# A change to a kernel

A Trainium2 kernel in raw Bass. Each change is traced through the code before it is run; then its result is given, and at the end why.

## The inputs

From the reference program:

~~~python
kernel_name = 'mk_seq_preln_d1_jaxref_r8_88c9b0'
~~~

The reference program's inputs, by name, type and shape:

~~~text
L0_attn_x: float32 [2, 512, 256]
L0_attn_W_qkv: float32 [6144, 256]
L0_attn_conv_w: float32 [6144, 4]
L0_attn_W_ab: float32 [32, 256]
L0_attn_b_ab: float32 [32]
L0_attn_W_g: float32 [2048, 256]
L0_attn_W_o: float32 [256, 2048]
L0_ffn_Wr: float32 [256, 12]
L0_ffn_br: float32 [12]
L0_ffn_w1: float32 [12, 256, 640]
L0_ffn_b1: float32 [12, 640]
L0_ffn_w2: float32 [12, 640, 256]
L0_ffn_b2: float32 [12, 256]
L0_ffn_Wp1: float32 [256, 128]
L0_ffn_bp1: float32 [128]
L0_ffn_Wp2: float32 [128, 1]
L0_ffn_bp2: float32 [1]
~~~

## The kernel

This version passes the check below. Parts that the changes do not touch are left out, as marked.

~~~python
from contextlib import ExitStack
import numpy as np
import concourse.bass as bass
# ... lines 4 to 9 stand in the diff
P = 128
B, SEQ, D = 2, 512, 256
TOK = B * SEQ
NT = TOK // P
NC = SEQ // P
KD = D // P
HEADS = 16
TAPS = 4
HG = 2
GROUPS = HEADS // HG
M = HG * NT
BLK = 32
NB = P // BLK
E, TOPK, I = 12, 3, 640
KI = I // P
LN_EPS = 1e-5
NORM_EPS2 = 1e-24
STREAMS = HG * B
# ... lines 28 to 33 left out
def block_kernel(nc, x, wqkvg, convw, wab, bab, wo, wr, br, w1, b1, w2, b2, wp1, bp1, wp2, bp2, out):
    with ExitStack() as ctx:
        def sb(name, shape, dt=F32):
            return ctx.enter_context(nc.sbuf_tensor(name, shape, dt))
        def sem(name):
            return ctx.enter_context(nc.semaphore(name))
        bank = [ctx.enter_context(nc.psum_tensor(f"bank{i}", [P, 512], F32)) for i in range(8)]
        decay_dram = nc.dram_tensor("decay_rows", [HEADS, TOK], F32).ap()
        chunk_decay_dram = nc.dram_tensor("chunk_decay_rows", [HEADS, NT], F32).ap()
        lower_dram = nc.dram_tensor("lower_blocks", [NB, M, BLK, BLK], F32).ap()
        invT_dram = nc.dram_tensor("inverse_blocks_t", [NB, M, BLK, BLK], F32).ap()
        inv_dram = nc.dram_tensor("inverse_blocks", [NB, M, BLK, BLK], F32).ap()
        resid = sb("resid", [P, NT, D])
        normedT = sb("normedT", [P, KD, TOK])
        ident = sb("ident", [P, P])
        ones = sb("ones", [P, P])
        stats = sb("stats", [P, NT, 6])
# ... lines 51 to 130 stand in the diff
            step(s)
# ... lines 132 to 138 stand in the diff
                                            ALU.subtract, ALU.mult)
            return s
        def wait_alone(eng, what, value):
            value = eng.to_reg(value)
            eng.wait_ge(consts, 9)
            eng.wait_ge(what, value)
        w_in = [sem("w_in_head0"), sem("w_in_head1")]
        decay_in = [sem("decay_in_b0"), sem("decay_in_b1")]
# ... lines 147 to 163 left out
        inverted = sem("inverted")
        inverse_t = sem("inverse_t")
        inv_out, inv_in = sem("inv_out"), sem("inv_in")
        merge_mm = sem("merge_mm")
        merge_v, merge_s = sem("merge_v"), sem("merge_s")
        ks_done, rhs_done, y_done, y_copied = sem("ks_done"), sem("rhs_done"), sem("y_done"), sem("y_copied")
        gain_done, inner_done, inner_scaled = sem("gain_done"), sem("inner_done"), sem("inner_scaled")
        o_done, state_done = sem("o_done"), sem("state_done")
# ... lines 172 to 181 stand in the diff
        ab_ready, ab_z, ab_exp, ab_sig = sem("ab_ready"), sem("ab_z"), sem("ab_exp"), sem("ab_sig")
        rows_ready, rows_sb, decay_cols, chunk_in = sem("rows_ready"), sem("rows_sb"), sem("decay_cols"), sem("chunk_in")
        dram_rows, decay_sb = sem("dram_rows"), sem("decay_sb")
        step1 = sem("step1")
        with nc.Block() as block:
            @block.sync
            def _(sp):
                sp.dma_start(resid[:, :, :], x.rearrange("(n p) d -> p n d", p=P)).then_inc(in_x, 16)
                sp.dma_start(wab_sb[:, :, :], wab).then_inc(in_small, 16)
                sp.dma_start(bab_sb[:, :], bab.partition_broadcast(P)).then_inc(in_small, 16)
# ... lines 192 to 195 left out
                sp.dma_start(chunk_decay[:, :, :], chunk_decay_dram.partition_broadcast(P)).then_inc(chunk_in, 16)
                sp.wait_ge(chunk_in, 16)
            @block.gpsimd
            def _(pool):
# ... lines 200 to 202 left out
                nc.gpsimd.memset(half[:, :], 0.5).then_inc(consts, 1)
                nc.gpsimd.memset(conv_far[:, :, :], 0.0).then_inc(consts, 1)
                nc.gpsimd.memset(invT[:, :, :], 0.0).then_inc(consts, 1)
                nc.gpsimd.memset(inv_low[:, :, :], 0.0).then_inc(consts, 1)
# ... lines 207 to 212 left out
            @block.vector
            def _(dve):
                count = [0]
                def step(ins):
                    count[0] += 1
                    ins.then_inc(step1, 1)
                    dve.wait_ge(step1, count[0])
# ... lines 220 to 226 stand in the diff
                dve.wait_ge(ab_ready, 1)
                dve.wait_ge(in_small, 32)
                nc.vector.tensor_tensor(alpha_beta[:, :, :], bank[4][:, 0:NT * 32].rearrange("p (n h) -> p n h", n=NT),
                                        bab_sb[:, :].unsqueeze(1).to_broadcast([P, NT, 32]), ALU.add).then_inc(ab_z, 1)
                dve.wait_ge(ab_exp, 1)
                step(nc.vector.tensor_scalar(alpha_beta[:, :, :], alpha_beta[:, :, :], 1.0, None, ALU.add))
                nc.vector.reciprocal(alpha_beta[:, :, :], alpha_beta[:, :, :]).then_inc(ab_sig, 1)
                dve.wait_ge(rows_ready, 1)
                for k in range(2):
                    s = nc.vector.tensor_copy(alpha_rows[:, k * 512:(k + 1) * 512], bank[5 + k][0:HEADS, :])
# ... lines 237 to 244 left out
                nc.vector.tensor_tensor_scan(decay_rows, reset_rows, impulse_rows, 0.0, ALU.mult, ALU.add).then_inc(rows_sb, 1)
# ... lines 246 to 253 left out
            def _(act):
                act.wait_ge(consts, 9)
                act.wait_ge(var_ready, 1)
                nc.scalar.activation(rstd[:, :].unsqueeze(2), mean_var[:, :, 1:2], ACT.Sqrt, bias=eps_col[:, :]).then_inc(std_ready, 1)
                act.wait_ge(ab_z, 1)
                nc.scalar.activation(alpha_beta[:, :, :], alpha_beta[:, :, :], ACT.Exp, scale=-1.0).then_inc(ab_exp, 1)
            @block.tensor
            def _(pe):
                pe.wait_ge(consts, 9)
                pe.wait_ge(normed_ready, 1)
                for k in range(KD):
                    for n in range(NT):
                        b_no = 2 * k + n // 4
# ... lines 267 to 290 left out
        def until(eng, what, per, g, k, alone=False):
            if isinstance(g, int) and g * per + k <= 0:
                return
            (wait_alone if alone else type(eng).wait_ge)(eng, what, g * per + (k + 1))
        def tokens(b, c=None):
            return slice(b * SEQ, (b + 1) * SEQ) if c is None else slice(b * SEQ + c * P, b * SEQ + (c + 1) * P)
# ... lines 297 to 302 left out
        with nc.Block() as block:
            @block.sync
            def _(sp):
                def load_w(g, hh):
                    sp.dma_start(w_sb[:, hh, :, :, :], wqkvg[bass.ds(g * HG + hh, 1)].squeeze(0)).then_inc(w_in[hh], 16)
                    sp.dma_start(cw_sb[:, hh, :, :], convw[bass.ds(g * HG + hh, 1)].squeeze(0)).then_inc(w_in[hh], 16)
# ... lines 309 to 311 left out
                def during_front(g, last, sub_g, back_g):
# ... lines 313 to 328 left out
                    sp.wait_ge(blocks_out, g * (16 * NB) + 16 * NB)
# ... lines 330 to 344 left out
                def load_wo(g, par):
                    until(sp, wo_added, 4, g, 0)
                    sp.dma_start(wo_sb[:, par, :, :], wo[bass.ds(g * HG, HG)].rearrange("h e d -> e h d")).then_inc(wo_in, 16)
# ... lines 348 to 365 left out
            def _(pe):
# ... lines 367 to 458 left out
                def back(g, par):
# ... lines 460 to 464 left out
                    for i in range(SLOTS + 3):
# ... lines 466 to 471 left out
                        if 1 <= i <= SLOTS:
# ... lines 473 to 484 left out
                            nc.tensor.matmul(bank[j % 3][:, 0:P], invT[:, m, :], rhs, start=True, stop=True).then_inc(y_done, 1)
# ... lines 486 to 510 left out
                    for n in range(NT):
# ... lines 512 to 514 left out
                        if n % 2:
                            s.then_inc(wo_done, 1)
# ... lines 517 to 530 left out
            def _(act):
                def turn_inverse(g):
                    until(act, inverted, 1, g, 1)
                    nc.scalar.copy(sub_in, sub_inv.rearrange("p a b -> p b a")).then_inc(inverse_t, 1)
                def front(g, par, sub_g):
                    def outer_taps(u):
# ... lines 537 to 545 left out
                        nc.scalar.activation(conv[:, u % 2, :], bank[typ][:, :], ACT.Copy,
                                             scale=cw_sb[:, hh, typ, 3:4]).then_inc(far_done, 1)
                        until(act, near_done, 3 * PAIRS, g, max(u - 1, 0))
                        nc.scalar.activation(conv_far[:, u % 2, 3:512], bank[typ][:, 0:509], ACT.Copy,
                                             scale=cw_sb[:, hh, typ, 0:1]).then_inc(far_done, 1)
                    def silu(u):
# ... lines 552 to 556 left out
                        dst = (qT[:, par, hh, tokens(b)], kT[:, par, hh, tokens(b)], vT[:, p % 2, :])[typ]
                        nc.scalar.activation(dst, conv[:, u % 2, :], ACT.Silu).then_inc(silu_done, 1)
                        if typ == 2:
                            until(act, proj_done, 4 * PAIRS, g, 4 * p + 4)
                            nc.scalar.activation(gated[:, par, hh, tokens(b)], bank[3][:, :], ACT.Silu).then_inc(silu_done, 1)
# ... lines 562 to 578 left out
                def merge(g):
                    until(act, merge_mm, 8, g, 2)
                    nc.scalar.mul(cross[96:128, :, 0:32], blocks_of(bank[2][96:128, :], 32), -1.0).then_inc(merge_s, 1)
                    until(act, merge_mm, 8, g, 3)
                    nc.scalar.copy(inv64[32:64, :, 0:32], blocks_of(bank[6][32:64, :], 32)).then_inc(merge_s, 1)
                    until(act, merge_mm, 8, g, 6)
                    nc.scalar.mul(cross[64:128, 8:16, :], blocks_of(bank[5][64:128, :], 64), -1.0).then_inc(merge_s, 1)
                    until(act, merge_mm, 8, g, 8)
                    nc.scalar.copy(invT[0:64, 8:16, 64:128], blocks_of(bank[0][0:64, :], 64)).then_inc(merge_s, 1)
                def back(g, par):
                    def inner(i):
# ... lines 590 to 592 left out
                        nc.scalar.activation(o_sb[:, i % 2, :], bank[3 + i % 2][:, 0:P], ACT.Copy,
                                             scale=qk_scales[:, par, hh, b * NC + c, 1:2]).then_inc(inner_scaled, 1)
                    for i in range(SLOTS + 1):
                        if i < SLOTS:
                            until(act, y_done, SLOTS, g, i + 1)
                            until(act, inner_done, SLOTS, g, max(i - 1, 0))
                            nc.scalar.copy(y_sb[:, i % 2, :], bank[i % 3][:, 0:P]).then_inc(y_copied, 1)
# ... lines 600 to 615 left out
            def _(pool):
                def front(g, par):
                    def add_outer(u):
                        until(pool, far_done, 6 * PAIRS, g, 2 * u + 2)
                        nc.gpsimd.tensor_tensor(conv[:, u % 2, :], conv[:, u % 2, :], conv_far[:, u % 2, :],
                                                ALU.add).then_inc(near_done, 1)
                    def square(p):
                        hh, b = divmod(p, B)
                        for qk, src in enumerate((qT, kT)):
# ... lines 625 to 627 left out
                            nc.gpsimd.tensor_tensor(squares[:, qk, :], s, s, ALU.mult).then_inc(squared, 1)
                    def roots(p):
                        until(pool, sums_read, PAIRS, g, p + 1)
                        until(pool, post_v, PAIRS, g, p)
                        nc.gpsimd.tensor_tensor(norms[:, 1, :], norms[:, 0, :], half[:, :], ALU.pow).then_inc(rooted, 1)
                    def impulse(p):
# ... lines 634 to 636 left out
                        nc.gpsimd.tensor_tensor(decayed[:, :, :], ident[:, :].unsqueeze(1).to_broadcast([P, NC, P]),
                                                qk_scales[:, par, hh, b * NC:(b + 1) * NC, 3:4].to_broadcast([P, NC, P]),
                                                ALU.mult).then_inc(impulses, 1)
# ... lines 640 to 655 left out
                    nc.gpsimd.memset(sub_inv.rearrange("p a b -> p (a b)")[:, 0:BLK * BLK:BLK + 1], 1.0).then_inc(cleared, 1)
# ... lines 657 to 662 left out
            def _(dve):
                def substitute(g, k):
                    s, part = divmod(k, 2)
# ... lines 666 to 678 left out
                    ins.then_inc(*((sub_step, 1) if k < SUB_STEPS - 1 else (inverted, 1)))
                def front(g, par, sub_g):
                    count = [0]
                    def step(ins):
                        count[0] += 1
                        ins.then_inc(front_step, 1)
                        until(dve, front_step, FRONT_STEPS, g, count[0])
                    def inner_taps(u):
# ... lines 687 to 692 left out
                        nc.vector.scalar_tensor_tensor(conv[:, u % 2, 2:512], bank[typ][:, 0:510],
                                                       cw_sb[:, hh, typ, 1:2], conv[:, u % 2, 2:512],
                                                       ALU.mult, ALU.add).then_inc(conv_done, 1)
                    def scales(p):
# ... lines 697 to 699 left out
                        nc.vector.tensor_scalar(norms[:, 0, :], bank[4][:, 0:8], NORM_EPS2, None, ALU.max).then_inc(sums_read, 1)
                        until(dve, sums_read, PAIRS, g, p + 1)
                        step(nc.vector.reciprocal(sc[:, :, 3:4], norms[:, 0, NC:2 * NC].unsqueeze(2)))
                        nc.vector.tensor_tensor(sc[:, :, 3:4], sc[:, :, 3:4],
                                                alpha_beta[:, b * NC:(b + 1) * NC, bass.ds(g * HG + (HEADS + hh), 1)],
                                                ALU.mult).then_inc(scaled, 1)
# ... lines 706 to 712 left out
                    def chunk_mats(p):
                        hh, b = divmod(p, B)
                        until(dve, impulses, PAIRS, g, p + 1)
                        dve.wait_ge(decay_in[b], g * (16 * HG) + 16 * (hh + 1))
                        step(nc.vector.tensor_tensor_scan(decayed[:, :, :].rearrange("p c t -> p (c t)"), decay_bc[:, b, :],
                                                          decayed[:, :, :].rearrange("p c t -> p (c t)"), 0.0, ALU.mult, ALU.add))
                        for c2 in range(2):
                            until(dve, products, 2 * PAIRS, g, 2 * p + c2 + 1)
                            m = hh * NT + b * NC + 2 * c2
                            nc.vector.tensor_tensor(masks[:, par, m:m + 2, :, :],
                                                    bank[6 + c2][:, :].rearrange("p (c a t) -> p c a t", c=2, a=2),
                                                    decayed[:, 2 * c2:2 * c2 + 2, :].unsqueeze(2).to_broadcast([P, 2, 2, P]),
                                                    ALU.mult).then_inc(post_m, 1)
                        until(dve, turned_k, PAIRS, g, p + 1)
                        nc.vector.tensor_tensor(vk[:, par, 1, hh, b * NC:(b + 1) * NC, :],
                                                bank[4][:, :].rearrange("p (c e) -> p c e", c=NC),
                                                decayed[:, :, P - 1:P].to_broadcast([P, NC, P]), ALU.mult).then_inc(post_k, 1)
# ... lines 730 to 751 left out
                def merge(g):
                    until(dve, merge_mm, 8, g, 1)
                    nc.vector.tensor_scalar(cross[32:64, :, 0:32], blocks_of(bank[0][32:64, :], 32), -1.0, None, ALU.mult).then_inc(merge_v, 1)
                    until(dve, merge_mm, 8, g, 3)
                    nc.vector.tensor_copy(invT[0:32, :, 32:64], blocks_of(bank[4][0:32, :], 32)).then_inc(merge_v, 1)
                    until(dve, merge_mm, 8, g, 4)
                    nc.vector.tensor_copy(invT[64:96, :, 96:128], blocks_of(bank[1][64:96, :], 32)).then_inc(merge_v, 1)
                    until(dve, merge_mm, 8, g, 5)
                    nc.vector.tensor_scalar(cross[64:128, 0:8, :], blocks_of(bank[3][64:128, :], 64), -1.0, None, ALU.mult).then_inc(merge_v, 1)
                    until(dve, merge_mm, 8, g, 7)
                    nc.vector.tensor_copy(invT[0:64, 0:8, 64:128], blocks_of(bank[7][0:64, :], 64)).then_inc(merge_v, 1)
                def back(g, par, sub_g):
                    def right_side(i):
# ... lines 765 to 768 left out
                        nc.vector.scalar_tensor_tensor(rhs_sb[:, i % 2, :], bank[i % 3][:, 0:P],
                                                       neg_decay[:, n, bass.ds(g * HG + hh, 1)], vk[:, par, 0, hh, n, :],
                                                       ALU.mult, ALU.add).then_inc(rhs_done, 1)
                    def gain(i):
                        c, s_no, hh, b, m = slot(i)
                        until(dve, gain_done, KS_SLOTS, g, i + 1)
                        if c == 0:
                            nc.vector.tensor_copy(state[:, s_no, :], bank[5][:, 0:P]).then_inc(state_done, 1)
                        else:
                            nc.vector.scalar_tensor_tensor(state[:, s_no, :], state[:, s_no, :],
                                                           chunk_decay[:, bass.ds(g * HG + hh, 1), b * NC + c], bank[5][:, 0:P],
                                                           ALU.mult, ALU.add).then_inc(state_done, 1)
                    def outputs(i):
                        c, s_no, hh, b, m = slot(i)
                        until(dve, inner_scaled, SLOTS, g, i + 1)
                        nc.vector.scalar_tensor_tensor(o_sb[:, i % 2, :], bank[3 + i % 2][:, P:2 * P],
                                                       qk_scales[:, par, hh, b * NC + c, 2:3], o_sb[:, i % 2, :],
                                                       ALU.mult, ALU.add).then_inc(o_done, 1)
                    def gate(c):
                        until(dve, o_turned, SLOTS, g, 4 * c + 4)
                        v = gated[:, par, :, :].rearrange("p h (b t) -> p h b t", b=B)[:, :, :, c * P:(c + 1) * P]
                        nc.vector.tensor_tensor(v, v, bank[6 + c % 2][:, :].rearrange("p (h b t) -> p h b t", h=HG, b=B),
                                                ALU.mult).then_inc(o_gated, 1)
# ... lines 792 to 803 left out
                    for q in range(4):
# ... lines 805 to 808 left out
                        nc.vector.tensor_tensor(resid[:, 2 * q:2 * q + 2, :], resid[:, 2 * q:2 * q + 2, :],
                                                bank[q][:, :].rearrange("p (n d) -> p n d", n=2), ALU.add).then_inc(wo_added, 1)
# ... lines 811 to 813 left out
                with dve.Fori(0, GROUPS // 2 - 1) as it:
                    for half_no in range(2):
                        g = it * 2 + half_no
                        front(g + 1, 1 - half_no, g)
                        merge(g)
                        back(g, half_no, g + 1)
                front(LAST, 1, LAST - 1)
                merge(LAST - 1)
                back(LAST - 1, 0, LAST)
                for k in range(SUB_STEPS - SUB_FRONT, SUB_STEPS):
# ... lines 824 to 884 stand in the diff
                pe.wait_ge(turned_sb3, 4)
                pe.wait_ge(e_small, 128)
                for n in range(NT):
                    for k in range(KD):
# ... lines 889 to 894 stand in the diff
                for n in range(NT):
                    s = nc.tensor.transpose(bank[6 + n // 4][0:E, (n % 4) * P:(n % 4 + 1) * P], token_w[:, n, :], ident[:, :])
# ... lines 897 to 925 stand in the diff
                            s = nc.tensor.matmul(bank[0][:, k * B + b:k * B + b + 1], acc[:, b * NC + c, k * P:(k + 1) * P], ones[:, 0:1],
                                                 start=c == 0, stop=c == NC - 1)
                s.then_inc(pool_mm, 1)
                pe.wait_ge(pool_sb, 1)
                for k in range(KD):
                    s = nc.tensor.matmul(bank[1][:, 0:B], wp1_sb[:, k, :], pooled[:, k * B:(k + 1) * B], start=k == 0, stop=k == KD - 1)
                s.then_inc(hid_mm, 1)
                pe.wait_ge(hid_sb, 1)
                nc.tensor.matmul(bank[2][:, 0:B], wp2_bc, hidden, start=True, stop=True).then_inc(phi_mm, 1)
# ... lines 935 to 950 stand in the diff
                step(nc.vector.tensor_tensor(logits, bank[4][:, 0:NT * E].rearrange("p (n e) -> p n e", n=NT),
                                             br_sb.unsqueeze(1).to_broadcast([P, NT, E]), ALU.add))
                step(nc.vector.tensor_reduce(row_max, logits, AX.X, ALU.max))
                nc.vector.tensor_tensor(logits, logits, row_max.unsqueeze(2).to_broadcast([P, NT, E]), ALU.subtract).then_inc(shifted, 1)
                dve.wait_ge(exped, 1)
                step(nc.vector.tensor_reduce(row_sum, probs, AX.X, ALU.add))
                step(nc.vector.reciprocal(row_inv, row_sum))
                step(nc.vector.tensor_tensor(probs, probs, row_inv.unsqueeze(2).to_broadcast([P, NT, E]), ALU.mult))
                for n in range(NT):
                    s = nc.vector.max(top8[:, n, :], probs[:, n, :])
                step(s)
                for n in range(NT):
                    s = nc.vector.max_index(top_idx[:, n, :], top8[:, n, :], probs[:, n, :])
                step(s)
                nc.vector.tensor_copy(top_no, top_idx[:, :, :])
                nc.vector.tensor_tensor(top_w, top8[:, :, 0:TOPK], top8[:, :, 0:1].to_broadcast([P, NT, TOPK]), ALU.subtract).then_inc(top_shift, 1)
                dve.wait_ge(top_exp, 1)
                step(nc.vector.tensor_reduce(top_sum, top_w, AX.X, ALU.add))
                step(nc.vector.reciprocal(top_sum, top_sum))
                step(nc.vector.tensor_tensor(top_w, top_w, top_sum.unsqueeze(2).to_broadcast([P, NT, TOPK]), ALU.mult))
                dve.wait_ge(expert_no_ready, 1)
                for k in range(TOPK):
                    one = pick_one if k else picked[:, :, 0:E]
                    step(nc.vector.tensor_tensor(one, expert_no.unsqueeze(1).to_broadcast([P, NT, E]),
                                                 top_no[:, :, k:k + 1].to_broadcast([P, NT, E]), ALU.is_equal))
                    if k:
                        step(nc.vector.tensor_tensor(picked[:, :, 0:E], picked[:, :, 0:E], pick_one, ALU.add))
                        step(nc.vector.tensor_tensor(pick_one, pick_one, top_w[:, :, k:k + 1].to_broadcast([P, NT, E]), ALU.mult))
                        step(nc.vector.tensor_tensor(picked[:, :, E:2 * E], picked[:, :, E:2 * E], pick_one, ALU.add))
# ... lines 980 to 985 stand in the diff
                step(nc.vector.tensor_tensor(expert_w[:, E:2 * E], bank[5][:, E:2 * E], expert_w[:, 0:E], ALU.mult))
                nc.vector.tensor_tensor(token_w, picked[:, :, 0:E], expert_w[:, E:2 * E].unsqueeze(1).to_broadcast([P, NT, E]),
                                        ALU.mult).then_inc(weights_ready, 1)
                dve.wait_ge(wT_ready, 1)
                for k in range(2):
                    s = nc.vector.tensor_copy(token_wT[0:E, k * 512:(k + 1) * 512], bank[6 + k][0:E, :])
# ... lines 992 to 1008 stand in the diff
                nc.vector.tensor_scalar(hidden, bank[1][:, 0:B], bp1_sb, 0.0, ALU.add, ALU.max).then_inc(hid_sb, 1)
                dve.wait_ge(phi_mm, 1)
                nc.vector.tensor_scalar(phi, bank[2][:, 0:B], bp2_sb, None, ALU.add).then_inc(phi_z, 1)
                dve.wait_ge(phi_exp, 1)
                step(nc.vector.tensor_scalar(phi, phi, 1.0, None, ALU.add))
                step(nc.vector.reciprocal(phi, phi))
                step(nc.vector.tensor_scalar(phi, phi, 0.7, -0.8, ALU.is_gt, ALU.mult))
                step(nc.vector.tensor_scalar(phi, phi, 1.0, None, ALU.add))
                for n in range(NT):
                    nc.vector.scalar_tensor_tensor(resid[:, n, :], acc[:, n, :], phi[:, n // NC:n // NC + 1], resid[:, n, :],
                                                   ALU.mult, ALU.add).then_inc(final, 1)
# ... lines 1020 to 1056 left out
~~~

## The check

Each version is built for the chip and then run in the instruction-level simulator with its race detector on. The run must end, and the outputs must be finite and agree with the reference within bounds. A version can fail by a data race, a semaphore race, a deadlock, NaN or inf, wrong values, a read of memory that it has not written, or a refusal by the build. The simulator fills memory that was never written with NaN and refuses most reads of bytes that still belong to an earlier tile.

## Change 1, to the kernel above

~~~diff
--- before.py
+++ after.py
@@ -4,6 +4,7 @@
 from concourse import mybir
 F32 = mybir.dt.float32
 U32 = mybir.dt.uint32
+F32R = mybir.dt.float32r
 ALU = mybir.AluOpType
 ACT = mybir.ActivationFunctionType
 AX = mybir.AxisListType
@@ -51,80 +52,53 @@
         mean_var = sb("mean_var", [P, NT, 2])
         rstd = sb("rstd", [P, NT])
         eps_col = sb("eps_col", [P, 1])
-        wab_sb = sb("wab_sb", [P, KD, 2 * HEADS])
-        bab_sb = sb("bab_sb", [P, 2 * HEADS])
-        alpha_beta = sb("alpha_beta", [P, NT, 2 * HEADS])
-        decay_from_start = sb("decay_from_start", [P, NT, HEADS])
-        neg_decay = sb("neg_decay", [P, NT, HEADS])
-        chunk_decay = sb("chunk_decay", [P, HEADS, NT])
-        qT = sb("qT", [P, 2, HG, TOK])
-        kT = sb("kT", [P, 2, HG, TOK])
-        gated = sb("gated", [P, 2, HG, TOK])
-        vk = sb("vk", [P, 2, 2, HG, NT, P])
-        masks = sb("masks", [P, 2, M, 2, P])
-        invT = sb("invT", [P, M, P])
-        inv_low = sb("inv_low", [P, M, 64])
+        attention_memory = ctx.enter_context(ExitStack())
+        def att_sb(name, shape, dt=F32):
+            return attention_memory.enter_context(nc.sbuf_tensor(name, shape, dt))
+        wab_sb = att_sb("wab_sb", [P, KD, 2 * HEADS])
+        bab_sb = att_sb("bab_sb", [P, 2 * HEADS])
+        alpha_beta = att_sb("alpha_beta", [P, NT, 2 * HEADS])
+        decay_from_start = att_sb("decay_from_start", [P, NT, HEADS])
+        neg_decay = att_sb("neg_decay", [P, NT, HEADS])
+        chunk_decay = att_sb("chunk_decay", [P, HEADS, NT])
+        qT = att_sb("qT", [P, 2, HG, TOK])
+        kT = att_sb("kT", [P, 2, HG, TOK])
+        gated = att_sb("gated", [P, 2, HG, TOK])
+        vk = att_sb("vk", [P, 2, 2, HG, NT, P])
+        masks = att_sb("masks", [P, 2, M, 2, P])
+        invT = att_sb("invT", [P, M, P])
+        inv_low = att_sb("inv_low", [P, M, 64])
         inv64 = inv_low[0:64, :, :]
         inv32 = inv_low[64:96, :, 0:BLK]
-        state = sb("state", [P, STREAMS, P])
-        qk_scales = sb("qk_scales", [P, 2, HG, NT, 4])
-        w_sb = sb("w_sb", [P, 2, KD, 4, P])
-        cw_sb = sb("cw_sb", [P, 2, 3, TAPS])
-        decay_bc = sb("decay_bc", [P, B, SEQ])
-        wo_sb = sb("wo_sb", [P, 2, HG, D])
-        conv = sb("conv", [P, 2, 512])
-        conv_far = sb("conv_far", [P, 2, 512])
-        vT = sb("vT", [P, 2, 512])
-        squares = sb("squares", [P, 2, 512])
-        decayed = sb("decayed", [P, NC, P])
-        norms = sb("norms", [P, 2, 8])
-        half = sb("half", [P, 8])
-        rhs_sb = sb("rhs_sb", [P, 2, P])
-        y_sb = sb("y_sb", [P, 2, P])
-        o_sb = sb("o_sb", [P, 2, P])
-        blocks = sb("blocks", [NB * M, 2, BLK, BLK])
+        state = att_sb("state", [P, STREAMS, P])
+        qk_scales = att_sb("qk_scales", [P, 2, HG, NT, 4])
+        w_sb = att_sb("w_sb", [P, 2, KD, 4, P])
+        cw_sb = att_sb("cw_sb", [P, 2, 3, TAPS])
+        decay_bc = att_sb("decay_bc", [P, B, SEQ])
+        wo_sb = att_sb("wo_sb", [P, 2, HG, D])
+        conv = att_sb("conv", [P, 2, 512])
+        conv_far = att_sb("conv_far", [P, 2, 512])
+        vT = att_sb("vT", [P, 2, 512])
+        squares = att_sb("squares", [P, 2, 512])
+        decayed = att_sb("decayed", [P, NC, P])
+        norms = att_sb("norms", [P, 2, 8])
+        half = att_sb("half", [P, 8])
+        rhs_sb = att_sb("rhs_sb", [P, 2, P])
+        y_sb = att_sb("y_sb", [P, 2, P])
+        o_sb = att_sb("o_sb", [P, 2, P])
+        blocks = att_sb("blocks", [NB * M, 2, BLK, BLK])
         sub_in, sub_inv = blocks[:, 0, :, :], blocks[:, 1, :, :]
-        cross = sb("cross", [P, M, 64])
-        sub_tmp = sb("sub_tmp", [P, 256])
+        cross = att_sb("cross", [P, M, 64])
+        sub_tmp = att_sb("sub_tmp", [P, 256])
         qT_flat = qT[:, :, :, :].rearrange("p s a b -> p (s a b)")
         kT_flat = kT[:, :, :, :].rearrange("p s a b -> p (s a b)")
         alpha_rows, reset_rows, impulse_rows, decay_rows = (qT_flat[0:HEADS, k * TOK:(k + 1) * TOK] for k in range(4))
         chunk_end_rows = kT_flat[0:HEADS, 0:NT]
-        w1_sb = [v[:, 0:KD * I].rearrange("p (k i) -> p k i", k=KD) for v in (qT_flat, kT_flat)]
-        w2_sb = [v[:, KD * I:KD * I + KI * D].rearrange("p (k d) -> p k d", k=KI) for v in (qT_flat, kT_flat)]
-        hT = [masks[:, :, :, :, :].rearrange("p s m a t -> p (s m a t)")[:, 0:KI * TOK].rearrange("p (k t) -> p k t", k=KI),
-              vk[:, :, :, :, :, :].rearrange("p s a h n t -> p (s a h n t)")[:, 0:KI * TOK].rearrange("p (k t) -> p k t", k=KI)]
-        gated_flat = gated[:, :, :, :].rearrange("p s h t -> p (s h t)")
-        acc = gated_flat[:, 0:NT * D].rearrange("p (n d) -> p n d", n=NT)
-        normed = gated_flat[:, NT * D:2 * NT * D].rearrange("p (n d) -> p n d", n=NT)
-        small = vk[:, :, :, :, :, :].rearrange("p s a h n t -> p (s a h n t)")[:, KI * TOK:]
-        def carve():
-            at = [0]
-            def take(*shape):
-                n = int(np.prod(shape))
-                v = small[:, at[0]:at[0] + n]
-                at[0] += n
-                if len(shape) == 2:
-                    v = v.rearrange("p (a b) -> p a b", a=shape[0])
-                return v
-            return take
-        take = carve()
-        wr_sb, br_sb = take(KD, E), take(E)
-        b1_sb, b2_sb = take(E, KI), take(D)
-        wp1_sb, bp1_sb, wp2_sb, bp2_sb = take(KD, P), take(1), take(1), take(1)
-        wp2_bc = take(P)
-        expert_no = take(E)
-        logits, probs = take(NT, E), take(NT, E)
-        row_max, row_sum, row_inv = take(NT), take(NT), take(NT)
-        top8, top_no, top_w = take(NT, 8), take(NT, 8), take(NT, TOPK)
-        top_sum = take(NT)
-        picked = take(NT, 2 * E)
-        pick_one = take(NT, E)
-        pick_sum, expert_w = take(2 * E), take(2 * E)
-        token_w = take(NT, E)
-        token_wT = take(TOK)
-        pooled, hidden, phi = take(2 * KD), take(B), take(B)
-        top_idx = ctx.enter_context(nc.sbuf_tensor("top_idx", [P, NT, 8], U32))
+        normed = gated[:, :, :, :].rearrange("p s h t -> p (s h t)")[:, 0:NT * D].rearrange("p (n d) -> p n d", n=NT)
+        def matmul_parts(out, lhs, rhs, first, last):
+            for i, (a, b) in enumerate(((0, 0), (0, 1), (1, 0))):
+                s = nc.tensor.matmul(out, lhs[a], rhs[b], start=first and i == 0, stop=last and i == 2)
+            return s
         def layernorm(dve, step):
             for n in range(NT):
                 s = nc.vector.bn_stats(stats[:, n, :], resid[:, n, :])
@@ -132,7 +106,7 @@
             for n in range(NT):
                 s = nc.vector.bn_aggr(mean_var[:, n, :], stats[:, n, :])
             return s
-        def apply_norm(dve, step):
+        def apply_norm(dve, step, normed):
             step(nc.vector.reciprocal(rstd[:, :], rstd[:, :]))
             for n in range(NT):
                 s = nc.vector.tensor_scalar(normed[:, n, :], resid[:, n, :], mean_var[:, n, 0:1], rstd[:, n:n + 1],
@@ -172,10 +146,13 @@
         o_turned, o_gated = sem("o_turned"), sem("o_gated")
         wo_done, wo_added = sem("wo_done"), sem("wo_added")
         front_step, sub_step = sem("front_step"), sem("sub_step")
+        h_mm, y_mm, y_acc = sem("h_mm"), sem("y_mm"), sem("y_acc")
+        w_high, w_split = sem("w_high"), sem("w_split")
+        h_relu, h_split = sem("h_relu"), sem("h_split")
         by_group = (proj_done, far_done, near_done, conv_done, silu_done, squared, sums_done, sums_read, rooted, scaled, impulses,
                     turned_v, turned_k, products, post_v, post_k, post_m, cleared, inverted, inverse_t, merge_mm, merge_v, merge_s,
                     ks_done, rhs_done, y_done, y_copied, gain_done, inner_done, inner_scaled, o_done, state_done, o_turned, o_gated,
-                    wo_done, wo_added, front_step, sub_step)
+                    wo_done, wo_added, front_step, sub_step, h_mm, h_relu, h_split, y_mm, y_acc, w_high, w_split)
         in_x, in_small = sem("in_x"), sem("in_small")
         consts, var_ready, std_ready, normed_ready = sem("consts"), sem("var_ready"), sem("std_ready"), sem("normed_ready")
         turned, turned_sb = sem("turned"), sem("turned_sb")
@@ -220,7 +197,7 @@
                 dve.wait_ge(in_x, 16)
                 layernorm(dve, step).then_inc(var_ready, 1)
                 dve.wait_ge(std_ready, 1)
-                apply_norm(dve, step).then_inc(normed_ready, 1)
+                apply_norm(dve, step, normed).then_inc(normed_ready, 1)
                 for k in range(4):
                     dve.wait_ge(turned, k + 1)
                     nc.vector.tensor_copy(normedT[:, k // 2, (k % 2) * 512:(k % 2 + 1) * 512], bank[k][:, :]).then_inc(turned_sb, 1)
@@ -824,61 +801,144 @@
                     substitute(LAST, k)
                 merge(LAST)
                 back(LAST, 1, None)
-        e_small, e_w = sem("e_small"), [sem("e_w_even"), sem("e_w_odd")]
+        attention_memory.close()
+        def moe_sb(name, shape, dt=F32):
+            return sb(name, shape, dt)[tuple(slice(None) for _ in shape)]
+        acc = moe_sb("acc", [P, NT, D])
+        normed_x = moe_sb("normed_x", [P, NT, D])
+        w1_raw, w2_raw = ([moe_sb(f"{w}_raw{par}", shape) for par in range(2)] for w, shape in (("w1", [P, KD, I]), ("w2", [P, KI, D])))
+        w1_sb, w2_sb = ([[moe_sb(f"{w}_{part}{par}", shape, F32R) for part in ("high", "low")] for par in range(2)]
+                        for w, shape in (("w1", [P, KD, I]), ("w2", [P, KI, D])))
+        hT = [[moe_sb(f"hT_{part}{par}", [P, KI, SEQ], F32R) for part in ("high", "low")] for par in range(2)]
+        h_raw = moe_sb("h_raw", [P, 4, SEQ])
+        x_parts = [moe_sb(f"x_{part}", [P, KD, TOK], F32R) for part in ("high", "low")]
+        wr_sb, br_sb = moe_sb("wr_sb", [P, KD, E]), moe_sb("br_sb", [P, E])
+        b1_sb, b2_sb = moe_sb("b1_sb", [P, E, KI]), moe_sb("b2_sb", [P, D])
+        wp1_sb, bp1_sb, wp2_sb, bp2_sb = moe_sb("wp1_sb", [P, KD, P]), moe_sb("bp1_sb", [P, 1]), moe_sb("wp2_sb", [P, 1]), moe_sb("bp2_sb", [P, 1])
+        wp2_bc = moe_sb("wp2_bc", [P, P])
+        expert_no = moe_sb("expert_no", [P, E])
+        logits, probs = moe_sb("logits", [P, NT, E]), moe_sb("probs", [P, NT, E])
+        row_max, row_sum, row_inv = moe_sb("row_max", [P, NT]), moe_sb("row_sum", [P, NT]), moe_sb("row_inv", [P, NT])
+        top8, top_no, top_w = moe_sb("top8", [P, NT, 8]), moe_sb("top_no", [P, NT, 8]), moe_sb("top_w", [P, NT, TOPK])
+        top_idx = moe_sb("top_idx", [P, NT, 8], U32)
+        top_sum = moe_sb("top_sum", [P, NT])
+        picked = moe_sb("picked", [P, NT, 2 * E])
+        pick_one = moe_sb("pick_one", [P, NT, E])
+        pick_sum, expert_w = moe_sb("pick_sum", [P, 2 * E]), moe_sb("expert_w", [P, 2 * E])
+        token_w = moe_sb("token_w", [P, NT, E])
+        token_wT = moe_sb("token_wT", [P, TOK])
+        pooled, hidden, phi = moe_sb("pooled", [P, 2 * KD]), moe_sb("hidden", [P, B]), moe_sb("phi", [P, B])
+        e_small = sem("e_small")
+        w1_in, w2_in = [sem("w1_in_even"), sem("w1_in_odd")], [sem("w2_in_even"), sem("w2_in_odd")]
         var3, std3, normed3, turned3, turned_sb3 = sem("var3"), sem("std3"), sem("normed3"), sem("turned3"), sem("turned_sb3")
         logits_ready, shifted, exped, top_shift, top_exp = sem("logits_ready"), sem("shifted"), sem("exped"), sem("top_shift"), sem("top_exp")
         picks, pick_sums, weights_ready, wT_ready, wT_sb = sem("picks"), sem("pick_sums"), sem("weights_ready"), sem("wT_ready"), sem("wT_sb")
         bias_mm, bias_sb = sem("bias_mm"), sem("bias_sb")
         expert_no_ready = sem("expert_no_ready")
-        h_mm, h_sb, y_mm, y_acc = sem("h_mm"), sem("h_sb"), sem("y_mm"), sem("y_acc")
+        x_high, x_split = sem("x_high"), sem("x_split")
         pool_mm, pool_sb, hid_mm, hid_sb, phi_mm, phi_z, phi_exp = (sem("pool_mm"), sem("pool_sb"), sem("hid_mm"), sem("hid_sb"),
                                                                     sem("phi_mm"), sem("phi_z"), sem("phi_exp"))
         final, stored = sem("final"), sem("stored")
         step3 = sem("step3")
-        H_PER, Y_PER = 2 * KI, NT
+        UNITS, PAIR_UNITS = 2 * E, 4
+        H_PER, Y_PER = KI, NC
+        LAST_PAIR = E // 2 - 1
         with nc.Block() as block:
             @block.sync
             def _(sp):
+                def load_expert(pair, par):
+                    e = pair * 2 + par
+                    until(sp, w_split, 2, e - 1, -1)
+                    sp.dma_start(w1_raw[par], w1[bass.ds(e, 1)].squeeze(0).rearrange("(k p) i -> p k i", p=P)).then_inc(w1_in[par], 16)
+                    until(sp, w_split, 2, e - 1, 0)
+                    sp.dma_start(w2_raw[par], w2[bass.ds(e, 1)].squeeze(0).rearrange("(k p) d -> p k d", p=P)).then_inc(w2_in[par], 16)
                 small_loads = [(wr_sb, wr), (br_sb, br.partition_broadcast(P)), (b1_sb, b1), (b2_sb[0:E, :], b2),
                                (wp1_sb, wp1), (bp1_sb, bp1), (wp2_sb, wp2), (bp2_sb, bp2.partition_broadcast(P))]
-                for dst, src in small_loads:
+                for i, (dst, src) in enumerate(small_loads):
                     sp.dma_start(dst, src).then_inc(e_small, 16)
-                with sp.Fori(0, E // 2) as pair:
+                    if i == 2:
+                        load_expert(0, 0)
+                load_expert(0, 1)
+                with sp.Fori(1, E // 2) as pair:
                     for par in range(2):
-                        sp.wait_ge(y_mm, pair * 2 * Y_PER if par == 1 else pair * 2 * Y_PER)
-                        sp.dma_start(w1_sb[par], w1[bass.ds(pair * 2 + par, 1)].squeeze(0).rearrange("(k p) i -> p k i", p=P)).then_inc(e_w[par], 16)
-                        sp.dma_start(w2_sb[par], w2[bass.ds(pair * 2 + par, 1)].squeeze(0).rearrange("(k p) d -> p k d", p=P)).then_inc(e_w[par], 16)
+                        load_expert(pair, par)
                 sp.wait_ge(final, NT)
                 sp.dma_start(out.rearrange("(n p) d -> p n d", p=P), resid[:, :, :]).then_inc(stored, 16)
                 sp.wait_ge(stored, 16)
             @block.gpsimd
             def _(pool):
+                def high_parts(pair, par):
+                    until(pool, h_mm, 2 * H_PER, pair * 2 + par - 1, 0)
+                    wait_alone(pool, w1_in[par], pair * 16 + 16)
+                    nc.gpsimd.tensor_copy(w1_sb[par][0], w1_raw[par]).then_inc(w_high, 1)
+                    until(pool, y_mm, 2 * Y_PER, pair * 2 + par - 1, 0)
+                    wait_alone(pool, w2_in[par], pair * 16 + 16)
+                    nc.gpsimd.tensor_copy(w2_sb[par][0], w2_raw[par]).then_inc(w_high, 1)
                 nc.gpsimd.iota(expert_no, pattern=[[1, E]], base=0, channel_multiplier=0,
                                allow_small_or_imprecise_dtypes=True).then_inc(expert_no_ready, 1)
+                pool.wait_ge(w1_in[0], 16)
+                nc.gpsimd.tensor_copy(w1_sb[0][0], w1_raw[0]).then_inc(w_high, 1)
+                for k in range(4):
+                    w = slice((k % 2) * 512, (k % 2 + 1) * 512)
+                    pool.wait_ge(turned_sb3, k + 1)
+                    pool.wait_ge(x_high, k + 1)
+                    nc.gpsimd.tensor_tensor(x_parts[1][:, k // 2, w], normedT[:, k // 2, w], x_parts[0][:, k // 2, w],
+                                            ALU.subtract).then_inc(x_split, 1)
+                pool.wait_ge(w2_in[0], 16)
+                nc.gpsimd.tensor_copy(w2_sb[0][0], w2_raw[0]).then_inc(w_high, 1)
+                high_parts(0, 1)
+                with pool.Fori(1, E // 2) as pair:
+                    for par in range(2):
+                        high_parts(pair, par)
             @block.scalar
             def _(act):
                 act.wait_ge(var3, 1)
                 nc.scalar.activation(rstd[:, :].unsqueeze(2), mean_var[:, :, 1:2], ACT.Sqrt, bias=eps_col[:, :]).then_inc(std3, 1)
+                for k in range(4):
+                    act.wait_ge(turned3, k + 1)
+                    nc.scalar.copy(x_parts[0][:, k // 2, (k % 2) * 512:(k % 2 + 1) * 512], bank[k][:, :]).then_inc(x_high, 1)
                 act.wait_ge(shifted, 1)
                 nc.scalar.activation(probs, logits, ACT.Exp).then_inc(exped, 1)
                 act.wait_ge(top_shift, 1)
                 nc.scalar.activation(top_w, top_w, ACT.Exp).then_inc(top_exp, 1)
+                def hidden_units(pair, q):
+                    for k in range(KI):
+                        until(act, h_split, PAIR_UNITS * H_PER, pair, max(q * H_PER + k - 3, 0), alone=True)
+                        until(act, h_mm, PAIR_UNITS * H_PER, pair, q * H_PER + k + 1, alone=True)
+                        nc.scalar.activation(h_raw[:, (q * KI + k) % 4, :], bank[(q * KI + k) % 4][:, :], ACT.Relu,
+                                             bias=b1_sb[:, bass.ds(pair * 2 + q // 2, 1), k])
+                        nc.scalar.activation(hT[q % 2][0][:, k, :], bank[(q * KI + k) % 4][:, :], ACT.Relu,
+                                             bias=b1_sb[:, bass.ds(pair * 2 + q // 2, 1), k]).then_inc(h_relu, 1)
+                act.wait_ge(e_small, 128)
                 with act.Fori(0, E // 2) as pair:
-                    for par in range(2):
-                        for r in range(H_PER):
-                            k, half_no = divmod(r, 2)
-                            wait_alone(act, h_mm, pair * 2 * H_PER + par * H_PER + r + 1)
-                            nc.scalar.activation(hT[par][:, k, half_no * 512:(half_no + 1) * 512], bank[r % 4][:, :], ACT.Relu,
-                                                 bias=b1_sb[:, bass.ds(pair * 2 + par, 1), k]).then_inc(h_sb, 1)
+                    for q in range(PAIR_UNITS):
+                        hidden_units(pair, q)
                 act.wait_ge(phi_z, 1)
                 nc.scalar.activation(phi, phi, ACT.Exp, scale=-1.0).then_inc(phi_exp, 1)
             @block.tensor
             def _(pe):
+                def first_product(pair, q):
+                    until(pe, w_split, 4, pair, 2 * (q // 2) + 1)
+                    for k in range(KI):
+                        until(pe, h_relu, PAIR_UNITS * H_PER, pair, max(q * H_PER + k - 3, 0))
+                        for kd in range(KD):
+                            s = matmul_parts(bank[(q * KI + k) % 4][:, :], [w[:, kd, k * P:(k + 1) * P] for w in w1_sb[q // 2]],
+                                             [x[:, kd, tokens(q % 2)] for x in x_parts], kd == 0, kd == KD - 1)
+                        s.then_inc(h_mm, 1)
+                def second_product(pair, q):
+                    until(pe, w_split, 4, pair, 2 * (q // 2) + 2)
+                    until(pe, h_split, PAIR_UNITS * H_PER, pair, (q + 1) * H_PER)
+                    for n in range(NC):
+                        until(pe, y_acc, PAIR_UNITS * Y_PER, pair, max(q * Y_PER + n - 3, 0))
+                        for k in range(KI):
+                            s = matmul_parts(bank[4 + n][:, 0:D], [h[:, k, n * P:(n + 1) * P] for h in hT[q % 2]],
+                                             [w[:, k, :] for w in w2_sb[q // 2]], k == 0, k == KI - 1)
+                        s.then_inc(y_mm, 1)
                 pe.wait_ge(normed3, 1)
                 for k in range(KD):
                     for n in range(NT):
                         b_no = 2 * k + n // 4
-                        s = nc.tensor.transpose(bank[b_no][:, (n % 4) * P:(n % 4 + 1) * P], normed[:, n, k * P:(k + 1) * P],
+                        s = nc.tensor.transpose(bank[b_no][:, (n % 4) * P:(n % 4 + 1) * P], normed_x[:, n, k * P:(k + 1) * P],
                                                 ident[:, :])
                         if n % 4 == 3:
                             s.then_inc(turned3, 1)
@@ -889,6 +949,8 @@
                         s = nc.tensor.matmul(bank[4][:, n * E:(n + 1) * E], normedT[:, k, n * P:(n + 1) * P], wr_sb[:, k, :],
                                              start=k == 0, stop=k == KD - 1)
                 s.then_inc(logits_ready, 1)
+                pe.wait_ge(x_split, 4)
+                first_product(0, 0)
                 pe.wait_ge(picks, 1)
                 nc.tensor.matmul(bank[5][:, 0:2 * E], ones[:, :], pick_sum, start=True, stop=True).then_inc(pick_sums, 1)
                 pe.wait_ge(weights_ready, 1)
@@ -897,29 +959,20 @@
                 s.then_inc(wT_ready, 1)
                 pe.wait_ge(wT_sb, 1)
                 for n in range(NT):
-                    s = nc.tensor.matmul(bank[n // 2][:, (n % 2) * D:(n % 2 + 1) * D], token_wT[0:E, n * P:(n + 1) * P], b2_sb[0:E, :],
+                    s = nc.tensor.matmul(bank[4 + n // 2][:, (n % 2) * D:(n % 2 + 1) * D], token_wT[0:E, n * P:(n + 1) * P], b2_sb[0:E, :],
                                          start=True, stop=True)
                     if n % 2:
                         s.then_inc(bias_mm, 1)
                 pe.wait_ge(bias_sb, 4)
-                with pe.Fori(0, E // 2) as pair:
-                    for par in range(2):
-                        pe.wait_ge(e_w[par], pair * 32 + 32)
-                        for r in range(H_PER):
-                            k, half_no = divmod(r, 2)
-                            pe.wait_ge(h_sb, pair * 2 * H_PER + max(par * H_PER + r - 3, 0))
-                            for kd in range(KD):
-                                s = nc.tensor.matmul(bank[r % 4][:, :], w1_sb[par][:, kd, k * P:(k + 1) * P],
-                                                     normedT[:, kd, half_no * 512:(half_no + 1) * 512], start=kd == 0, stop=kd == KD - 1)
-                            s.then_inc(h_mm, 1)
-                        pe.wait_ge(h_sb, pair * 2 * H_PER + (par + 1) * H_PER)
-                        for n in range(NT):
-                            pe.wait_ge(y_acc, pair * 2 * Y_PER + max(par * Y_PER + n - 3, 0))
-                            for k in range(KI):
-                                s = nc.tensor.matmul(bank[4 + n % 4][:, 0:D], hT[par][:, k, n * P:(n + 1) * P], w2_sb[par][:, k, :],
-                                                     start=k == 0, stop=k == KI - 1)
-                            s.then_inc(y_mm, 1)
-                pe.wait_ge(y_acc, E * Y_PER)
+                with pe.Fori(0, LAST_PAIR) as pair:
+                    for q in range(PAIR_UNITS):
+                        first_product(pair + (q + 1) // PAIR_UNITS, (q + 1) % PAIR_UNITS)
+                        second_product(pair, q)
+                for q in range(PAIR_UNITS):
+                    if q < PAIR_UNITS - 1:
+                        first_product(LAST_PAIR, q + 1)
+                    second_product(LAST_PAIR, q)
+                until(pe, y_acc, Y_PER, UNITS, 0)
                 for k in range(KD):
                     for b in range(B):
                         for c in range(NC):
@@ -935,16 +988,35 @@
             @block.vector
             def _(dve):
                 count = [0]
+                def low_part(low, whole, high):
+                    return nc.vector.tensor_tensor(low, whole, high, ALU.subtract)
+                def weights(pair, par, which):
+                    until(dve, w_high, 4, pair, 2 * par + which + 1)
+                    low_part((w1_sb, w2_sb)[which][par][1], (w1_raw, w2_raw)[which][par], (w1_sb, w2_sb)[which][par][0]).then_inc(w_split, 1)
+                def hidden_units(pair, q):
+                    for k in range(KI):
+                        until(dve, h_relu, PAIR_UNITS * H_PER, pair, q * H_PER + k + 1)
+                        low_part(hT[q % 2][1][:, k, :], h_raw[:, (q * KI + k) % 4, :], hT[q % 2][0][:, k, :]).then_inc(h_split, 1)
+                def accumulate(pair, q):
+                    for n in range(NC):
+                        done = q * Y_PER + n
+                        until(dve, y_mm, PAIR_UNITS * Y_PER, pair, done + 1)
+                        until(dve, y_acc, PAIR_UNITS * Y_PER, pair, max(done - NT + 1, 0))
+                        row = (q % 2) * NC + n
+                        nc.vector.scalar_tensor_tensor(acc[:, row, :], bank[4 + n][:, 0:D],
+                                                       token_w[:, row, bass.ds(pair * 2 + q // 2, 1)], acc[:, row, :],
+                                                       ALU.mult, ALU.add).then_inc(y_acc, 1)
                 def step(ins):
                     count[0] += 1
                     ins.then_inc(step3, 1)
                     dve.wait_ge(step3, count[0])
                 layernorm(dve, step).then_inc(var3, 1)
                 dve.wait_ge(std3, 1)
-                apply_norm(dve, step).then_inc(normed3, 1)
+                apply_norm(dve, step, normed_x).then_inc(normed3, 1)
                 for k in range(4):
                     dve.wait_ge(turned3, k + 1)
                     nc.vector.tensor_copy(normedT[:, k // 2, (k % 2) * 512:(k % 2 + 1) * 512], bank[k][:, :]).then_inc(turned_sb3, 1)
+                weights(0, 0, 0)
                 dve.wait_ge(e_small, 128)
                 nc.vector.tensor_copy(wp2_bc, wp2_sb.to_broadcast([P, P]))
                 dve.wait_ge(logits_ready, 1)
@@ -980,6 +1052,8 @@
                     else:
                         step(nc.vector.tensor_tensor(picked[:, :, E:2 * E], one, top_w[:, :, 0:1].to_broadcast([P, NT, E]), ALU.mult))
                 nc.vector.tensor_reduce(pick_sum, picked.rearrange("p n e -> p e n"), AX.X, ALU.add).then_inc(picks, 1)
+                hidden_units(0, 0)
+                weights(0, 0, 1)
                 dve.wait_ge(pick_sums, 1)
                 step(nc.vector.tensor_scalar(expert_w[:, 0:E], bank[5][:, 0:E], 1.0, None, ALU.max))
                 step(nc.vector.reciprocal(expert_w[:, 0:E], expert_w[:, 0:E]))
@@ -992,17 +1066,19 @@
                 s.then_inc(wT_sb, 1)
                 for q in range(4):
                     dve.wait_ge(bias_mm, q + 1)
-                    nc.vector.tensor_copy(acc[:, 2 * q:2 * q + 2, :], bank[q][:, :].rearrange("p (n d) -> p n d", n=2)).then_inc(bias_sb, 1)
+                    nc.vector.tensor_copy(acc[:, 2 * q:2 * q + 2, :], bank[4 + q][:, :].rearrange("p (n d) -> p n d", n=2)).then_inc(bias_sb, 1)
                 dve.wait_ge(bias_sb, 4)
-                with dve.Fori(0, E // 2) as pair:
-                    for par in range(2):
-                        for n in range(NT):
-                            done = par * Y_PER + n
-                            dve.wait_ge(y_mm, pair * 2 * Y_PER + done + 1)
-                            dve.wait_ge(y_acc, pair * 2 * Y_PER + max(done - NT + 1, 0))
-                            nc.vector.scalar_tensor_tensor(acc[:, n, :], bank[4 + n % 4][:, 0:D],
-                                                           token_w[:, n, bass.ds(pair * 2 + par, 1)], acc[:, n, :],
-                                                           ALU.mult, ALU.add).then_inc(y_acc, 1)
+                with dve.Fori(0, LAST_PAIR) as pair:
+                    for q in range(PAIR_UNITS):
+                        weights(pair + (q // 2 + 1) // 2, (q // 2 + 1) % 2, q % 2)
+                        hidden_units(pair + (q + 1) // PAIR_UNITS, (q + 1) % PAIR_UNITS)
+                        accumulate(pair, q)
+                for q in range(PAIR_UNITS):
+                    if q < 2:
+                        weights(LAST_PAIR, 1, q)
+                    if q < PAIR_UNITS - 1:
+                        hidden_units(LAST_PAIR, q + 1)
+                    accumulate(LAST_PAIR, q)
                 dve.wait_ge(pool_mm, 1)
                 nc.vector.tensor_scalar(pooled, bank[0][:, 0:2 * KD], 1.0 / SEQ, None, ALU.mult).then_inc(pool_sb, 1)
                 dve.wait_ge(hid_mm, 1)
~~~

### Trace

1. The hunks in order.
 - `F32R` is added.
 - Attention tensors move to `attention_memory`; the carved views go; `normed` becomes the first NT*D floats of `gated`; `matmul_parts` is new.
 - `apply_norm` takes its target.
 - `h_mm, y_mm, y_acc, w_high, w_split, h_relu, h_split` join `by_group`.
 - The first block calls `apply_norm(dve, step, normed)`.
 - Attention memory closes and MoE tensors are allocated; SP, Pool, ACT and PE are rewritten, ACT and PE around units of (pair, q).
 - PE issues `first_product(0, 0)` early; bias banks move from 0-3 to 4-7; loops are pipelined.
 - DVE gains `weights`, `hidden_units`, `accumulate`.

2. Semaphore base. `until` waits for `g * per + (k + 1)`. `until(act, inverted, 1, g, 1)` at g=0 needs 2 although one increment comes per group. The passing code therefore needs a base of 1 on `by_group` members; the lines that give it are left out. All seven new names used with `until` are in that tuple. `x_high`, `x_split`, `w1_in`, `w2_in` are outside it and are waited raw (4, `pair * 16 + 16`). The two conventions are not mixed.

3. Space in KiB. acc 8, normed_x 8, raw weights 20, split weights 40, hT 4 x 10 = 40, h_raw 8, x_parts 16 make 140; small tensors add about 10.5, the persistent ones about 18. That is roughly 169, far under the 208 usable that the Trainium skill gives. The close follows the attention Block, and no ctx tensor is printed between the attention allocations and it.

4. First writers. w raw: DMA. High parts: Pool. Low parts: DVE. `x_parts[0]`: ACT; `x_parts[1]`: Pool after `turned_sb3` and `x_high`. h_raw and hT high: ACT; hT low: DVE. `b2_sb[0:E]` and `token_wT[0:E]` are read only where written. ACT reads `b1_sb` after `e_small` 128, which is all eight loads. Pool touches SBUF only.

5. Weight raw buffers. Does load e overwrite raw data still being split? For e=2 the w1 wait is 2*1-1+1 = 2, i.e. one split after base, which is w1 of expert 0. The w2 wait is 3, two splits, w2 of expert 0. For e=11: 19 splits (w1 of 9) and 20 (w2 of 9). Pool's read precedes DVE's through `w_high`. Each `w*_in[par]` has only one DMA in flight, so its threshold cannot be met by another.

6. Split weights. Pool for e=2 waits for 10 real `h_mm`: expert 0's two units of five. For w2 it waits for 8 `y_mm`. DVE `weights` waits `w_high` 4*pair+2*par+which+1, and Pool produces w1,w2 per expert in that order. The DVE low write inherits the PE wait through Pool. DVE calls: (0,0,0), (0,0,1), then q=0,1 give par 1, q=2,3 give the next pair's par 0; the tail gives (5,1,0), (5,1,1). All 24 occur once, in order.

7. Hidden banks. Unit i=q*5+k uses bank i%4. PE at i=4 waits for one `h_relu`, freeing bank 0; at i=19 it waits for 16 in that pair, matching i-4=15. At a pair start the clamp demands all 20 of the previous pair, stricter and already reachable. ACT reads the bank twice, the increment being on the second; the ACT queue is strict FIFO per the Trainium skill, and the earlier code likewise signals a series on its last instruction. h_raw slot i%4 is guarded by `h_split` i-3 the same way.

8. hT reuse. Can ACT overwrite hT[q%2] while PE still reads unit u-2? PE order is fp(u-1), sp(u-2), fp(u), sp(u-1). ACT waits for fp(u)'s `h_mm`, and matmuls complete in program order, so sp(u-2) has finished. DVE's low write waits on `h_relu`, inheriting this. DVE's old read of the high part is covered since sp(u-2) waited for `h_split`.

9. Output. Bank 4+n is reused after four outputs; j=4 waits y_acc 1, j=15 waits 12. `acc` rows return after eight; at done=8 the wait is 1, and DVE waits on its own completion. The final `until(pe, y_acc, Y_PER, UNITS, 0)` is 96 real, 24*4.

10. Startup cycle? PE stops in fp(0,0) at k=4 for `h_relu`. ACT reaches it after `shifted` and `top_shift`; DVE gets there with `logits_ready` (already issued by PE), `w_high` 1 and Pool's iota. DVE raises `picks` before `hidden_units(0, 0)`, whose five products PE supplies before waiting for `picks`. `weights(0, 0, 1)` needs Pool's w2 copy, behind x_split, whose inputs ACT and DVE gave. No cycle.

11. Steady cycle? DVE: weights(next), hidden(u+1), accumulate(u). PE: fp(u+1), sp(u). sp(u) needs accumulate(u-1), in DVE's previous trip. For q=2, weights(pair+1,0,0) needs Pool after `h_mm` of both units of the pair's first expert, units 0 and 1, done. For q=3, w2 needs sp(0), sp(1), issued before. Tail q=0..3 matches on both queues. ACT covers 24 units.

12. Bias and router. Banks 4-7 receive bias after `wT_sb`; bank 4's logits and bank 5's pick sums were read before `weights_ready`, banks 6-7 before `wT_sb`. Banks 0-3 may hold unit 0 without collision. sp(0) follows `bias_sb` 4.

13. Bank reads after the transposes. Both ACT's `nc.scalar.copy(x_parts[0]...)` and DVE's `tensor_copy(normedT...)` wait only for `turned3` k+1 and read bank k. Nothing orders them. The Trainium skill's PSUM page says simultaneous reads by two engines on one bank and quadrant raise PSUM_COLLISION on silicon. Neither modifies the bytes, so a conflict of values does not arise; whether the race detector counts two reads as a bank conflict is not shown. PE overwrites only after `turned_sb3` 4 and `x_split` 4. This stays open as a risk.

14. Numbers. Products high*high, high*low, low*high drop only low*low. The start flag sits on part 0 of the first kd and the stop on part 2 of the last. Every matmul pair is F32R on both sides, with tiles written as F32R by their engines; N is 512 and 256, within one bank. The router keeps fp32 `normedT`, so the top-k choice is unaffected.

15. Forecast. Counts, lifetimes and queue orders close. The riskiest new writes are ACT's into hT, closed by `until(act, h_mm, ...)` with PE order. The remaining doubt is the unordered read pair of step 13, which would surface as a bank conflict; a pass is more likely.

Verdict before the run: it passes the check (chance of passing: 71 in 100).

### Result

The version failed with a data race.

~~~text
PsumBankConflict: PSUM bank conflict (core 0): Activation READ(bank0) and the earlier DVE READ(bank0) both use PSUM bank 0, partitions 0-31, and nothing orders them: the earlier instruction is DVE instruction #1435 and engine Activation is only synchronized with DVE instructions through #1434.
Prior Instruction I-8397 : DVE TensorCopy wait:S[turned3]>=1 out=[dt.float32@normedT_set:[[2048, 128], [1, 512]]] in=[dt.float32@bank0_set:[[512, 128], [1, 512]]]  update:S[turned_sb3]++1
Current Instruction I-7133 : ACT TensorCopy wait:S[turned3]>=1 out=[dt.float32r@x_high_set:[[2048, 128], [1, 512]]] in=[dt.float32@bank0_set:[[512, 128], [1, 512]]]  update:S[x_high]++1
~~~

## Trying a fix

Step 13 found it: ACT I-7133 (`x_high`) and DVE I-8397 (`turned_sb3`) both wait only for `turned3` >= 1 and read bank 0. ACT knows DVE through #1434, not #1435. The added ACT loop must wait for `turned_sb3`, for all four banks.

~~~diff
--- before.py
+++ after.py
@@ -896,5 +896,5 @@
                 nc.scalar.activation(rstd[:, :].unsqueeze(2), mean_var[:, :, 1:2], ACT.Sqrt, bias=eps_col[:, :]).then_inc(std3, 1)
                 for k in range(4):
-                    act.wait_ge(turned3, k + 1)
+                    act.wait_ge(turned_sb3, k + 1)
                     nc.scalar.copy(x_parts[0][:, k // 2, (k % 2) * 512:(k % 2 + 1) * 512], bank[k][:, :]).then_inc(x_high, 1)
                 act.wait_ge(shifted, 1)
~~~

DVE raises `turned_sb3` once per bank, in order, after its read, so count k + 1 orders ACT's read of bank k behind it and, through DVE's own wait, behind PE's transposes. DVE needs nothing from ACT between those four copies, so no cycle arises, and no count or space changes. Later reuse of banks 0-3 still follows `x_split` 4. A second fault in the large pipelined part, hidden by this early stop, is the main risk. Chance of passing: 82 in 100.

The patched version passed the check.

The pass confirms the missing order and, in the simulator only since the patched version was not run on a chip, that no second fault was hidden. It cures the fault: ACT's read of `bank[k]` now follows DVE's. The overlap of the two reads of one bank is given up; ACT may still read `bank[k]` while DVE reads the next one. Making DVE's copy wait for `x_high` k + 1 instead would also order the pair.

## Why change 1 failed

The rule is in the Trainium skill's PSUM page: two engines must not access one PSUM bank and 32-partition quadrant at the same time, reads against reads included. Before the change only DVE read the transposes in these banks, so this pair did not exist.

A chip can be harmed: the page measured ScalarE reads overlapping VectorE reads on trn2 as PSUM_COLLISION, with mostly wrong data in the readers. This kernel's own overlap on a chip was not run.

The trace in hindsight. Step 13 found the exact pair, then went wrong at "Neither modifies the bytes, so a conflict of values does not arise". The page it cites says the opposite: overlapping reads of one bank and quadrant mostly return wrong data. It was right that the check's text does not say whether its race detector counts two reads of one bank, but the page's rule was reason enough to expect a failure. Step 15 then let a certain missing order weigh less than the counts that closed.

Step 7 leans partly on earlier code signalling a series on its last instruction, which is a precedent and not a rule. Its conclusion holds by the strict FIFO of the ACT queue that it also cites, and the patched version keeps those lines and passes. The recounted figures of steps 3, 5, 6 and 7 hold: 140 KiB, 19 and 20 splits, 10 and 8 increments, 16 at i=19.

To carry over. When a change adds an access by a second engine to a PSUM bank and quadrant that another engine uses, check that one access is ordered after the other's completion; two engines' reads of one bank and quadrant conflict just as a read and a write do. Two waits for the same semaphore value, as here, give no such order.
